# A change to a kernel

A Trainium2 kernel in raw Bass. Each change is traced through the code before it is run; then its result is given, and at the end why.

## The inputs

From the reference program:

~~~python
kernel_name = 'mk_conv_preact_d1_conv_nchw384_r2_6287c4'
_drawn_inputs = setup_inputs
def setup_inputs(seed: int=0):
    np.random.seed(seed)
    _w = jnp.asarray
    def _rec_inputs():
        import jax
        import jax.numpy as jnp
        _gk = jax.random.key(seed)
        x = -0.0001538 + 1 * jax.random.normal(jax.random.fold_in(_gk, 1), (16, 192, 32, 32), jnp.float32)
        return x
    x = _rec_inputs()
    def _L0_conv_setup():
        import jax, jax.numpy as jnp
        import numpy as np
        DIM = 192
        DIM_HEAD = 32
        NUM_HEAD = DIM // DIM_HEAD
        SCALE = DIM_HEAD ** (-0.5)
        key = jax.random.key(seed)
        k1, k2, k3, k4 = jax.random.split(key, 4)
        x = jax.random.normal(k1, (16, DIM, 32, 32), dtype=jnp.float32)
        qkv_w = jax.random.normal(k2, (3 * DIM, DIM), dtype=jnp.float32) * DIM ** (-0.5)
        proj_w = jax.random.normal(k3, (DIM, DIM), dtype=jnp.float32) * DIM ** (-0.5)
        proj_b = jax.random.normal(k4, (DIM,), dtype=jnp.float32) * 0.01
        return {'x': x, 'qkv_w': qkv_w, 'proj_w': proj_w, 'proj_b': proj_b}
    _L0_conv_all = _L0_conv_setup()
    _L0_conv_in = {k: v for k, v in _L0_conv_all.items() if k in ('qkv_w', 'proj_w', 'proj_b')}
    del _L0_conv_all
    return {'x': x, 'L0_conv_qkv_w': _L0_conv_in['qkv_w'], 'L0_conv_proj_w': _L0_conv_in['proj_w'], 'L0_conv_proj_b': _L0_conv_in['proj_b']}
def setup_inputs(seed=0):
    import zlib
    import numpy as np
    out = dict(_drawn_inputs(seed))
    spreads = {}
    factors = {'L0_conv_proj_b': 6.007}
    for name, (base, spread) in spreads.items():
        noise = np.random.default_rng([zlib.crc32(name.encode()), seed]).standard_normal(out[name].shape)
        drawn = base * np.exp(spread * noise) if base else spread * noise
        out[name] = jnp.asarray(drawn.astype(out[name].dtype))
    for name, factor in factors.items():
        out[name] = (out[name] * factor).astype(out[name].dtype)
    return out
~~~

## The kernel

This version passes the check below. Parts that the changes do not touch are left out, as marked.

~~~python
from contextlib import ExitStack
from math import sqrt
import numpy as np
import concourse.bass as bass
from concourse import mybir
F32 = mybir.dt.float32
F16 = mybir.dt.float16
ALU = mybir.AluOpType
ACT = mybir.ActivationFunctionType
AX_X = mybir.AxisListType.X
BATCH = 16
C = 192
H = W = 32
N = H * W
HEADS = 6
D = C // HEADS
GROUPS = 32
GROUP = C // GROUPS
EPS = 1e-5
SCALE = D ** -0.5
P = 128
HALF = 512
HALVES = N // HALF
TILES = N // P
PAIRS = HEADS // 2
SLOTS = PAIRS * TILES
CB = C - P
SCORE_UNITS = 4
SCORE_BANKS = 2
MAX_BANKS = 3
MAX_UNITS = SCORE_UNITS * SLOTS // MAX_BANKS
RING = 4
PAIR_RING = 4
OM = C // 2
STACK = 3 * D
SHIFTED = STACK + 2
SHIFT = 2.0 ** 15
LIMIT = 8192.0
XHAT_MAX = sqrt(GROUP * N)
PROJ_LIMIT = 64.0
LEAD = 12
SHIFT_SLOTS = {5: 1, 13: 2, 21: 0}
STATS_AT = ((16, 1), (16, 3), (17, 1), (17, 3))
AGGREGATE_AT = (20, 2)
MEAN_SLOT, VAR_SLOT = 0, 2
XHAT_AT = ((3, 3), (4, 1), (5, 3), (6, 1), (6, 3), (7, 3), (9, 1), (9, 3))
XLO_SLOTS = (8, 10)
QK_FIRST_SLOTS = (12, 13, 14, 15, 16, 17)
QK_SECOND_SLOTS = (17, 19, 22)
V_SECOND_SLOTS = (14, 15, 18, 20)
V_SLOTS = (7, 8, 11, 14)
QK_SLOTS = (12, 16, 19)
QK_LATE_SLOTS = (3, 4, 6)
PROJ_SLOTS = (17, 18, 20, 22)
EXTRA_SLOTS = (*SHIFT_SLOTS, MEAN_SLOT, VAR_SLOT, *V_SLOTS, *QK_SLOTS, *QK_LATE_SLOTS, *PROJ_SLOTS)
assert len(set(EXTRA_SLOTS)) == len(EXTRA_SLOTS)
STACK_SLOTS = {7: 0, 9: 1, 11: 2}
LOAD_SLOT = 10
PAIR = 2
PAIR_COUNTED = PAIR + 3
PAIRS_A_HEAD = TILES // PAIR
BIAS_SLOT = 9
HEADS_TAKEN = TILES
SUMS_TAKEN = TILES + 4
SUMS_SPREAD = TILES + 5
INVERTED = TILES + 6
INV_SPREAD = TILES + 7
DIVIDED = TILES + 11
MOVED = (23, 22, 22)
COUNT_UNIT, HEADS_UNIT, SUMS_UNIT = 3, 2, 3
STATS = 9
XHAT = 8
LO = 2
MOVE = 16
ATTN_MOVES = 4
STACK_MOVES = 6
class Step:
    def __init__(self, b, at, extras):
        self.b = b
        self.parity = at % 2
        self.attend = 0 <= at < BATCH
        self.follow = 0 <= at + 1 < BATCH
        self.project_in = 0 <= at + 2 < BATCH
        self.take_stats = 0 <= at + 3 < BATCH
        self.tail = 0 <= at - 1 < BATCH
# ... lines 86 to 89 left out
    def extra(self, s):
        if s in SHIFT_SLOTS and (self.follow if SHIFT_SLOTS[s] == 0 else self.attend):
            return "shift", SHIFT_SLOTS[s]
        if self.project_in and s in (MEAN_SLOT, VAR_SLOT):
            return ("mean", 0) if s == MEAN_SLOT else ("var", 0)
        if self.follow and s in self.v_slots:
            return "v", self.v_slots.index(s)
        if self.project_in and s in self.qk_slots:
            return "qk", self.qk_slots.index(s)
        if self.late and s in QK_LATE_SLOTS:
            return "qk", len(QK_SLOTS) + QK_LATE_SLOTS.index(s)
        if self.tail and s in PROJ_SLOTS:
            return "proj", PROJ_SLOTS.index(s)
        return None
    def maxed(self, s):
        if s < SLOTS - LEAD:
            return (self.b, self.parity, s + LEAD) if self.attend else None
        return (self.b + 1, 1 - self.parity, s + LEAD - SLOTS) if self.follow else None
    def shifted(self, pair):
        return (self.b + 1, 1 - self.parity) if pair == 0 else (self.b, self.parity)
    def made(self, i):
        return (self.b + 2, self.parity) if i < len(self.qk_slots) else (self.b + 1, 1 - self.parity)
    def ordinal(self, slot):
        return self.extras + sum(self.extra(s) is not None for s in range(slot))
    def due(self, s, offset, every):
        at = s - offset
        if at % every == 0 and at >= 0 and self.attend:
            return [(self.b, self.parity, at // every)]
        if at % every == 0 and -SLOTS <= at < 0 and self.tail:
            return [(self.b - 1, 1 - self.parity, (at + SLOTS) // every)]
        return []
    def moved(self, s):
        return [x for p in range(PAIRS) for x in self.due(s, MOVED[p], TILES) if x[2] == p]
SPREAD = 4 * HALF // P
SETUP = 19
LOOP_FIRST, LOOP_END = 1, 13
def run_steps(eng, step):
    extras = 0
    for at in range(-3, LOOP_FIRST):
        st = Step(at, at, extras)
        step(st)
        extras = st.ordinal(SLOTS)
    per = Step(LOOP_FIRST, LOOP_FIRST, 0).ordinal(SLOTS)
    with eng.Fori(0, (LOOP_END - LOOP_FIRST) // 2) as i:
        for k in range(2):
            step(Step(2 * i + (LOOP_FIRST + k), LOOP_FIRST + k, 2 * per * i + (extras + per * k)))
    extras += per * (LOOP_END - LOOP_FIRST)
    for at in range(LOOP_END, BATCH + 1):
        st = Step(at, at, extras)
        step(st)
        extras = st.ordinal(SLOTS)
def due(count):
    return not isinstance(count, int) or count > 0
def group_norm_attention(nc, x, qkv_wT, proj_wT, proj_b, group_mean, identity, out):
    with ExitStack() as ctx:
        def sb(name, shape, dt):
            return ctx.enter_context(nc.sbuf_tensor(name, shape, dt))
        def psum(name, shape):
            return ctx.enter_context(nc.psum_tensor(name, shape, F32))
        def sem(name):
            return ctx.enter_context(nc.semaphore(name))
        scores_ps = psum("scores_ps", [P, SCORE_BANKS, HALF])
        max_ps = psum("max_ps", [P, MAX_BANKS, HALF])
        extra_ps = psum("extra_ps", [P, HALF])
        heads_ps = psum("heads_ps", [P, HALF])
        sums_ps = psum("sums_ps", [P, HALF])
        q_stack = sb("q_stack", [P, 2, HEADS, N], F16)
        k_stack = sb("k_stack", [P, 2, HEADS, N], F16)
        v_sb = sb("v_sb", [P, 2, TILES, C], F32)
        probs = sb("probs", [P, 2, RING, N], F32)
        prob_pairs = sb("prob_pairs", [P, 2, PAIR_RING, N], F32)
        xhat_a_hi = sb("xhat_a_hi", [P, 2, N], F16)
        xhat_a_lo = sb("xhat_a_lo", [P, 2, N], F16)
        xhat_b = sb("xhat_b", [P, 2, N], F16)
# ... lines 164 to 168 left out
        sums_sb = sb("sums_sb", [P, HALF], F32)
        sums_spread = sb("sums_spread", [P, SPREAD], F32)
        inv_spread = sb("inv_spread", [P, SPREAD], F32)
        inv_rows = nc.dram_tensor("inv_rows", (4, HALF), F32, kind="Internal").ap()
# ... lines 173 to 177 left out
        attn_a_lo = sb("attn_a_lo", [P, N], F16)
        attn_b = sb("attn_b", [P, N], F16)
        x_res = sb("x_res", [OM, 2, N], F32)
        w_f32 = prob_pairs[:, 0, 0:2, 0:3 * C]
        wp_f32 = prob_pairs[:, 0, 2:4, 0:C]
        w_abs = prob_pairs[:, 1, 0:2, 0:3 * C]
        wp_abs = prob_pairs[:, 1, 2:4, 0:C]
        w_hi = sb("w_hi", [P, 2, 3 * C], F16)
        w_lo = sb("w_lo", [P, 2, 3 * C], F16)
        wp_hi = sb("wp_hi", [P, 2, C], F16)
        wp_lo = sb("wp_lo", [P, 2, C], F16)
        bias = sb("bias", [OM, 2], F32)
# ... lines 190 to 192 left out
        ones = sb("ones", [P, P], F32)
# ... lines 194 to 223 left out
        extra_filled = sem("extra_filled")
        extra_freed = sem("extra_freed")
# ... lines 226 to 229 left out
        shift_moved = sem("shift_moved")
        scores_ready = sem("scores_ready")
        probs_ready = sem("probs_ready")
        pairs_added = sem("pairs_added")
        heads_done = sem("heads_done")
        sums_done = sem("sums_done")
        heads_taken = sem("heads_taken")
        sums_taken = sem("sums_taken")
        sums_spread_out = sem("sums_spread_out")
        inverted = sem("inverted")
        inv_gathered = sem("inv_gathered")
        inv_broadcast = sem("inv_broadcast")
        divided = sem("divided")
        heads_hi_ready = sem("heads_hi_ready")
        heads_lo_ready = sem("heads_lo_ready")
        res_seen = sem("res_seen")
        res_biased = sem("res_biased")
        attn_moved = sem("attn_moved")
        res_loaded = sem("res_loaded")
# ... lines 249 to 251 left out
        def _(sp):
            sp.dma_start(w_f32[:, 0, :], qkv_wT[0:P, :]).then_inc(const_loaded, MOVE)
            for r in range(2):
                sp.dma_start(w_f32[CB * r:CB * (r + 1), 1, :], qkv_wT[P:C, :]).then_inc(const_loaded, MOVE)
            sp.dma_start(wp_f32[:, 0, :], proj_wT[0:P, :]).then_inc(const_loaded, MOVE)
            for r in range(2):
                sp.dma_start(wp_f32[CB * r:CB * (r + 1), 1, :], proj_wT[P:C, :]).then_inc(const_loaded, MOVE)
            sp.dma_start(bias[:, :], proj_b).then_inc(const_loaded, MOVE)
            sp.dma_start(ident[:, :], identity).then_inc(const_loaded, MOVE)
# ... lines 261 to 266 left out
            def load_x(j):
                sp.dma_start(x_sb[:, 0, :], x[j, 0:P, :]).then_inc(x_loaded, MOVE)
                for r in range(2):
                    sp.dma_start(x_sb[CB * r:CB * (r + 1), 1, :], x[j, P:C, :]).then_inc(x_loaded, MOVE)
# ... lines 271 to 278 left out
            def step(st):
                b = st.b
                for s in range(SLOTS):
# ... lines 282 to 285 left out
                    if s in STACK_SLOTS and st.late:
                        sp.wait_ge(extra_freed, st.ordinal(QK_LATE_SLOTS[-1]) + 1)
                        stack_pair(1 - st.parity, STACK_SLOTS[s])
                    if s > 0 and st.extra(s - 1) is not None and st.extra(s - 1)[0] == "shift":
                        p = st.extra(s - 1)[1]
                        j, par = st.shifted(p)
                        sp.wait_ge(shift_step, 2 * (PAIRS * j + p + 1))
                        for part in range(2):
                            sp.dma_start(q_stack[STACK + part:STACK + part + 1, par, 2 * p:2 * p + 2, :],
                                         shift_rows[:, part, :]).then_inc(shift_moved, MOVE)
                    for j, par, p in st.due(s, SUMS_SPREAD, TILES):
                        k = PAIRS * j + p
                        sp.wait_ge(sums_taken, k + 1)
                        sp.dma_start(sums_spread[:, :], sums_sb[0:P:D, :]
                                     ).then_inc(sums_spread_out, MOVE)
                    for j, par, p in st.due(s, INV_SPREAD, TILES):
                        k = PAIRS * j + p
# ... lines 303 to 308 left out
                    for j, par, p in st.moved(s):
                        if p == 0 and st.tail:
                            sp.wait_ge(extra_freed, st.ordinal(PROJ_SLOTS[-1]) + 1)
                        sp.wait_ge(heads_lo_ready, PAIRS * j + p + 1)
                        for half in range(HALVES):
# ... lines 314 to 333 left out
        def _(pe):
# ... lines 335 to 341 left out
            def row_max(st, s, u):
                j, par, s = st.maxed(s)
                p, tile = divmod(s, TILES)
                a, half = divmod(u, 2)
                h = 2 * p + a
                turn, bank = divmod(SCORE_UNITS * s + u, MAX_BANKS)
                g = MAX_UNITS * j + turn
                if tile == 0 and u == 0:
                    pe.wait_ge(stacked[p], MOVE * STACK_MOVES * (j + 1))
                if due(g):
                    pe.wait_ge(max_read[bank], g)
                pe.matmul(max_ps[:, bank, :], q_stack[0:STACK, par, h, P * tile:P * (tile + 1)],
                          k_stack[0:STACK, par, h, HALF * half:HALF * (half + 1)],
                          start=True, stop=True).then_inc(max_filled[bank], 1)
            def fill(st, s, part):
                kind, i = st.extra(s)
                g = st.ordinal(s)
                if part == 0 and due(g):
                    pe.wait_ge(extra_freed, g)
                last = None
                if kind == "shift" and part == 0:
                    pe.wait_ge(neg_max_ready, PAIRS * st.shifted(i)[0] + i + 1)
                    last = pe.transpose(extra_ps[0:2 * TILES, 0:P], neg_max[:, :], ident[:, :])
                elif kind in ("mean", "var") and part == 0:
                    pe.wait_ge(stats_step, STATS * (st.b + 2) + (6 if kind == "mean" else 9))
                    for t in range(2):
                        per_chan = (chan_stats[:, 0, 0:1], chan_stats[0:CB, 1, 0:1]) if kind == "mean" else \
                            (chan_var[:, 0:1], chan_var[0:CB, 1:2])
                        pe.matmul(extra_ps[:, t:t + 1], mean_a[:, t, :], per_chan[0], start=True, stop=False)
                        last = pe.matmul(extra_ps[:, t:t + 1], mean_b[:, t, :], per_chan[1],
                                         start=False, stop=True)
                elif kind == "qk":
                    t, half = divmod(i, 2)
                    j, par = st.made(i)
                    if i == 0 and part == 0:
                        pe.wait_ge(xlo_ready, LO * (j + 1))
                    o, n = slice(P * t, P * (t + 1)), slice(HALF * half, HALF * (half + 1))
                    last = product(part, extra_ps[:, :], w_hi[:, :, o], w_lo[:, :, o], xhat_a_hi[:, par, n],
                                   xhat_a_lo[:, par, n], xhat_b[:, par, n])
                elif kind == "v":
                    par, o = 1 - st.parity, slice(2 * C, 3 * C)
                    n = slice(P * (2 * i + part), P * (2 * i + part + 1))
                    to = extra_ps[:, C * part:C * (part + 1)]
                    pe.matmul(to, xhat_a_hi[:, par, n], w_hi[:, 0, o], start=True, stop=False)
                    pe.matmul(to, xhat_a_hi[:, par, n], w_lo[:, 0, o], start=False, stop=False)
                    pe.matmul(to, xhat_a_lo[:, par, n], w_hi[:, 0, o], start=False, stop=False)
                    pe.matmul(to, xhat_b[:, par, n], w_hi[:, 1, o], start=False, stop=False)
                    second = pe.matmul(to, xhat_b[:, par, n], w_lo[:, 1, o], start=False, stop=True)
                    last = second if part == 1 else None
                elif kind == "proj":
                    t, half = divmod(i, 2)
                    if i == 0 and part == 0:
                        pe.wait_ge(attn_moved, MOVE * ATTN_MOVES * PAIRS * st.b)
                    o, n = slice(OM * t, OM * (t + 1)), slice(HALF * half, HALF * (half + 1))
                    last = product(part, extra_ps[0:OM, :], wp_hi[:, :, o], wp_lo[:, :, o], attn_a_hi[:, n],
                                   attn_a_lo[:, n], attn_b[:, n])
                if last is not None:
                    last.then_inc(extra_filled, 1)
            def product(part, to, hi, lo, a_hi, a_lo, b):
                if part == 0:
                    pe.matmul(to, hi[:, 0, :], a_hi, start=True, stop=False)
                    pe.matmul(to, lo[:, 0, :], a_hi, start=False, stop=False)
                    pe.matmul(to, hi[:, 0, :], a_lo, start=False, stop=False)
                    return None
                pe.matmul(to, hi[:, 1, :], b, start=False, stop=False)
                return pe.matmul(to, lo[:, 1, :], b, start=False, stop=True)
            def score(st, s, u):
# ... lines 409 to 415 left out
                pe.matmul(scores_ps[:, u_bank(s, u), :],
                          k_stack[0:SHIFTED, st.parity, h, P * tile:P * (tile + 1)],
                          q_stack[0:SHIFTED, st.parity, h, HALF * half:HALF * (half + 1)],
                          start=True, stop=True).then_inc(scores_ready, 1)
            def weigh(b, par, s):
                p, tile = divmod(s, TILES)
                pe.wait_ge(probs_ready, SCORE_UNITS * (SLOTS * b + s + 1))
                if tile == 0 and due(PAIRS * b + p):
                    pe.wait_ge(heads_taken, PAIRS * b + p)
                for half in range(HALVES):
                    for a in range(2):
                        at, h = D * (2 * half + a), 2 * p + a
                        last = pe.matmul(heads_ps[at:at + D, :],
                                         v_sb[:, par, tile, D * h:D * (h + 1)],
                                         probs[:, a, s % RING, HALF * half:HALF * (half + 1)],
                                         start=(tile == 0), stop=(tile == TILES - 1))
                last.then_inc(heads_done, 1)
            def count(b, q):
                p, at_pair = divmod(q, PAIRS_A_HEAD)
                pe.wait_ge(pairs_added, 2 * (SLOTS // PAIR * b + q + 1))
                if at_pair == 0 and due(PAIRS * b + p):
                    pe.wait_ge(sums_taken, PAIRS * b + p)
                for half in range(HALVES):
                    for a in range(2):
                        at = D * (2 * half + a)
                        last = pe.matmul(sums_ps[at:at + D, :], ones[:, 0:D],
                                         prob_pairs[:, a, q % PAIR_RING, HALF * half:HALF * (half + 1)],
                                         start=(at_pair == 0), stop=(at_pair == PAIRS_A_HEAD - 1))
                last.then_inc(sums_done, 1)
            pe.wait_ge(setup, SETUP)
            pe.wait_ge(shift_set, 1)
            def step(st):
                for s in range(SLOTS):
                    for u in range(SCORE_UNITS):
                        if st.attend:
                            score(st, s, u)
                        if u == 1:
                            if s == 0 and st.tail:
                                weigh(st.b - 1, 1 - st.parity, SLOTS - 1)
                            elif s > 0 and st.attend:
                                weigh(st.b, st.parity, s - 1)
                        if u >= 2 and st.extra(s) is not None:
                            fill(st, s, u - 2)
                        if u == COUNT_UNIT:
                            for j, par, q in st.due(s, PAIR_COUNTED, PAIR):
                                count(j, q)
                        if st.maxed(s) is not None:
                            row_max(st, s, u)
            run_steps(pe, step)
        @block.scalar
        def _(act):
            def take(st, s):
                kind, i = s > 0 and st.extra(s - 1) or (None, 0)
                if kind in ("qk", "v"):
                    g = st.ordinal(s - 1)
                    act.wait_ge(extra_filled, g + 1)
                if kind == "qk":
                    t, half = divmod(i, 2)
                    if i == 0 and due(st.b + 2):
                        for p in range(PAIRS):
                            act.wait_ge(stacked[p], MOVE * STACK_MOVES * (st.b + 2))
                    nc.scalar.copy(qk_hi[:, t, HALF * half:HALF * (half + 1)],
                                   extra_ps[:, :]).then_inc(qk_hi_ready, 1)
                elif kind == "v":
                    nc.scalar.copy(v_sb[:, 1 - st.parity, 2 * i:2 * i + 2, :].rearrange("p t c -> p (t c)"),
                                   extra_ps[:, 0:2 * C]).then_inc(extra_freed, 1)
            def split_heads(st, s):
                for j, par, p in st.due(s, DIVIDED + 1, TILES):
                    k = PAIRS * j + p
                    act.wait_ge(divided, k + 1)
                    if due(k):
                        act.wait_ge(attn_moved, MOVE * ATTN_MOVES * k)
                    nc.scalar.copy(heads_hi[:, :], heads_out[:, :]).then_inc(heads_hi_ready, 1)
            def normalise(st, k):
                t, hi, half = k // 4, k // 2 % 2, k % 2
                if k == 0:
                    act.wait_ge(rstd_step, 2 * (st.b + 3))
                    if due(st.b + 2):
                        act.wait_ge(xlo_ready, LO * (st.b + 2))
                n = slice(HALF * half, HALF * (half + 1))
                to = (xhat[:, t, n], (xhat_a_hi, xhat_b)[t][:, st.parity, n])[hi]
                nc.scalar.activation(to, x_sb[:, t, n], ACT.Identity, bias=neg_mu_rstd[:, t:t + 1],
                                     scale=rstd[:, t:t + 1]).then_inc(xhat_ready, 1)
            def copy_heads(st, s):
                for j, par, p in st.due(s, HEADS_TAKEN, TILES):
                    k = PAIRS * j + p
                    act.wait_ge(heads_done, TILES * (k + 1))
                    if due(k - 1):
                        act.wait_ge(divided, k - 1)
                    nc.scalar.copy(heads_sb[:, (par + p) % 2, :], heads_ps[:, :]).then_inc(heads_taken, 1)
            def copy_sums(st, s):
                for j, par, p in st.due(s, SUMS_TAKEN, TILES):
                    k = PAIRS * j + p
                    act.wait_ge(sums_done, PAIRS_A_HEAD * (k + 1))
                    if due(k):
                        act.wait_ge(sums_spread_out, MOVE * k)
                    nc.scalar.copy(sums_sb[:, :], sums_ps[:, :]).then_inc(sums_taken, 1)
            def between(st, s, u):
                if u == 1:
                    split_heads(st, s)
                if st.project_in and (s, u) in XHAT_AT:
                    normalise(st, XHAT_AT.index((s, u)))
                if u == HEADS_UNIT:
                    copy_heads(st, s)
                if u == SUMS_UNIT:
                    copy_sums(st, s)
            def step(st):
                for s in range(SLOTS):
                    take(st, s)
                    if st.attend:
                        for u in range(SCORE_UNITS):
                            a, half = divmod(u, 2)
                            g = SCORE_UNITS * (SLOTS * st.b + s) + u
                            if u == 0 and due(SLOTS * st.b + s - RING + 1):
                                act.wait_ge(heads_done, SLOTS * st.b + s - RING + 1)
                                act.wait_ge(pairs_added, 2 * (SLOTS // 2 * st.b + (s - RING) // 2 + 1))
                            act.wait_ge(scores_ready, g + 1)
                            nc.scalar.activation(probs[:, a, s % RING, HALF * half:HALF * (half + 1)],
                                                 scores_ps[:, u_bank(s, u), :], ACT.Exp,
                                                 scale=exp_scale[:, 0:1]).then_inc(probs_ready, 1)
                            between(st, s, u)
                    else:
                        for u in range(SCORE_UNITS):
                            between(st, s, u)
            run_steps(act, step)
        @block.gpsimd
        def _(pool):
            nc.gpsimd.memset(k_stack[STACK:SHIFTED, :, :, :], SHIFT).then_inc(shift_set, 1)
            def step(st):
                for s in range(SLOTS):
                    if st.project_in and s == VAR_SLOT:
                        pool.wait_ge(extra_freed, st.ordinal(s) + 1)
                        nc.gpsimd.tensor_tensor(rstd[:, :], var_eps[:, :], minus_half[:, :],
                                                ALU.pow).then_inc(rstd_step, 1)
                        pool.wait_ge(rstd_step, 2 * (st.b + 2) + 1)
                        nc.gpsimd.tensor_tensor(neg_mu_rstd[:, :], neg_mu[:, :], rstd[:, :],
                                                ALU.mult).then_inc(rstd_step, 1)
                    if st.project_in and s == XLO_SLOTS[0]:
                        pool.wait_ge(xhat_ready, XHAT * (st.b + 2) + XHAT // 2)
                        nc.gpsimd.tensor_tensor(xhat_a_lo[:, st.parity, :], xhat[:, 0, :],
                                                xhat_a_hi[:, st.parity, :], ALU.subtract).then_inc(xlo_ready, 1)
                    if st.project_in and s == XLO_SLOTS[1]:
                        pool.wait_ge(xhat_ready, XHAT * (st.b + 3))
                        if st.attend:
                            pool.wait_ge(pairs_added, 2 * (SLOTS // 2 * st.b + s // 2))
                        else:
                            pool.wait_ge(xlo_ready, 2 * (st.b + 2) + 1)
                        nc.gpsimd.tensor_tensor(xhat_b[CB:P, st.parity, :], xhat[CB:P, 1, :],
                                                xhat_b[CB:P, st.parity, :], ALU.subtract).then_inc(xlo_ready, 1)
                        pool.wait_ge(xlo_ready, 2 * (st.b + 3))
                    for j, par, p in st.due(s, DIVIDED, TILES):
                        k = PAIRS * j + p
                        pool.wait_ge(inv_broadcast, MOVE * (k + 1))
                        if due(k):
                            pool.wait_ge(heads_lo_ready, k)
                        nc.gpsimd.tensor_tensor(heads_out[:, :], heads_sb[:, (par + p) % 2, :], inv_sb[:, :],
                                                ALU.mult).then_inc(divided, 1)
                    for j, par, p in st.due(s, DIVIDED + 2, TILES):
                        k = PAIRS * j + p
                        pool.wait_ge(heads_hi_ready, k + 1)
                        nc.gpsimd.tensor_tensor(heads_lo[:, :], heads_out[:, :], heads_hi[:, :],
                                                ALU.subtract).then_inc(heads_lo_ready, 1)
                    if st.tail and s == BIAS_SLOT:
                        pool.wait_ge(res_loaded, MOVE * st.b)
                        pool.sem_inc(res_seen, 1)
                        for t in range(2):
                            nc.gpsimd.tensor_scalar(x_res[:, t, :], x_res[:, t, :], bias[:, t:t + 1], None,
                                                    ALU.add).then_inc(res_biased, 1)
                    if st.attend and s % 2 == 1:
                        j = s // 2
                        for a in range(2):
                            pool.wait_ge(probs_ready, SCORE_UNITS * (SLOTS * st.b + s) + 2 * (a + 1))
                            counted = SLOTS // PAIR * st.b + j - PAIR_RING + 1
                            if a == 0 and due(counted):
                                pool.wait_ge(sums_done, counted)
                            nc.gpsimd.tensor_tensor(prob_pairs[:, a, j % PAIR_RING, :],
                                                    probs[:, a, (s - 1) % RING, :],
                                                    probs[:, a, s % RING, :], ALU.add).then_inc(pairs_added, 1)
            run_steps(pool, step)
        @block.vector
        def _(dve):
            nc.vector.memset(minus_half[:, :], -0.5)
            nc.vector.memset(ones[:, :], 1.0).then_inc(setup, 1)
            dve.wait_ge(const_loaded, MOVE * 14)
            for t in range(2):
                for w, absolute in ((w_f32, w_abs), (wp_f32, wp_abs)):
                    nc.vector.scalar_tensor_tensor(out=absolute[:, t, :], in0=w[:, t, :], scalar=-1.0,
                                                   in1=w[:, t, :], op0=ALU.mult,
                                                   op1=ALU.max).then_inc(setup, 1)
            dve.wait_ge(l1_ready, 1)
            nc.vector.tensor_reduce(l1_max[:, 0:2], scores_ps[:, 0:2, 0:C], AX_X, ALU.max).then_inc(setup, 1)
            nc.vector.tensor_reduce(l1_max[:, 2:3], max_ps[:, 0, 0:C], AX_X, ALU.max).then_inc(setup, 1)
            nc.vector.tensor_reduce(l1_max[:, 3:4], extra_ps[:, 0:C], AX_X, ALU.max).then_inc(setup, 1)
# ... lines 609 to 638 left out
            def statistics(st):
                dve.wait_ge(stats_step, STATS * (st.b + 3) + 4)
                dve.sem_inc(halves_seen, 1)
                for t in range(2):
                    nc.vector.bn_aggr(chan_stats[:, t, :],
                                      half_stats[:, t, :, :].rearrange("p a b -> p (a b)")).then_inc(stats_step, 1)
            def row_max(st, s, u):
                j, par, s = st.maxed(s)
                p, tile = divmod(s, TILES)
                a, half = divmod(u, 2)
                k = PAIRS * j + p
                turn, bank = divmod(SCORE_UNITS * s + u, MAX_BANKS)
                dve.wait_ge(max_filled[bank], MAX_UNITS * j + turn + 1)
                if tile == 0 and u == 0 and due(k):
                    dve.wait_ge(neg_max_ready, k)
                nc.vector.tensor_reduce(half_max[:, a, tile, half:half + 1], max_ps[:, bank, :], AX_X,
                                        ALU.max).then_inc(max_read[bank], 1)
            def read(st, s):
                kind, i = st.extra(s)
                g = st.ordinal(s)
                if kind == "shift":
                    k = PAIRS * st.shifted(i)[0] + i
                    dve.wait_ge(extra_filled, g + 1)
                    if due(k):
                        dve.wait_ge(shift_moved, MOVE * 2 * k)
                    turned = extra_ps[0:2 * TILES, 0:P]
                    nc.vector.tensor_scalar(shift_rows[:, 0, :], turned, 1.0 / SHIFT, None,
                                            ALU.mult).then_inc(shift_step, 1)
                    dve.wait_ge(shift_step, 2 * k + 1)
                    nc.vector.scalar_tensor_tensor(out=shift_rows[:, 1, :], in0=turned, scalar=1.0 / SHIFT,
                                                   in1=shift_rows[:, 0, :], op0=ALU.mult,
# ... lines 670 to 698 left out
                elif kind == "qk":
# ... lines 700 to 702 left out
                    nc.vector.tensor_tensor(qk_lo[:, t, n], extra_ps[:, :], qk_hi[:, t, n],
                                            ALU.subtract).then_inc(extra_freed, 1)
            def step(st):
                for s in range(SLOTS):
                    for u in range(SCORE_UNITS):
                        if u == 0 and s > 0 and st.extra(s - 1) is not None:
                            read(st, s - 1)
                        if st.take_stats and (s, u) in STATS_AT:
                            half_statistics(st, STATS_AT.index((s, u)))
                        if st.take_stats and (s, u) == AGGREGATE_AT:
                            statistics(st)
                        if st.maxed(s) is not None:
                            row_max(st, s, u)
                    for j, par, p in st.due(s, INVERTED, TILES):
                        k = PAIRS * j + p
                        dve.wait_ge(sums_spread_out, MOVE * (k + 1))
                        if due(k):
                            dve.wait_ge(inv_gathered, MOVE * k)
                        nc.vector.reciprocal(inv_spread[:, :], sums_spread[:, :]).then_inc(inverted, 1)
                    if st.maxed(s) is not None and st.maxed(s)[2] % TILES == TILES - 1:
                        j, par, at = st.maxed(s)
                        for bank in range(MAX_BANKS):
                            dve.wait_ge(max_read[bank], MAX_UNITS * j
                                        + (SCORE_UNITS * (at + 1) - bank + MAX_BANKS - 1) // MAX_BANKS)
                        nc.vector.tensor_reduce(neg_max[:, :],
                                                half_max[:, :, :, :].rearrange("p a t h -> p (a t) h"),
                                                AX_X, ALU.max, negate=True).then_inc(neg_max_ready, 1)
            run_steps(dve, step)
def u_bank(s, u):
    return (SCORE_UNITS * s + u) % SCORE_BANKS
def kernel(x, L0_conv_qkv_w, L0_conv_proj_w, L0_conv_proj_b):
    import concourse.bacc as bacc
# ... lines 735 to 747 left out
    ins = [nc.dram_tensor(name, a.shape, mybir.dt.from_np(a.dtype), kind="ExternalInput").ap()
           for name, a in arrays.items()]
    out = nc.dram_tensor("out", (BATCH, C, N), F32, kind="ExternalOutput").ap()
# ... lines 751 to 754 left out
~~~

## The check

Each version is built for the chip and then run in the instruction-level simulator with its race detector on. The run must end, and the outputs must be finite and agree with the reference within bounds. A version can fail by a data race, a semaphore race, a deadlock, NaN or inf, wrong values, a read of memory that it has not written, or a refusal by the build. The simulator fills memory that was never written with NaN and refuses most reads of bytes that still belong to an earlier tile.

## Change 1, to the kernel above

~~~diff
--- before.py
+++ after.py
@@ -26,11 +26,14 @@
 SLOTS = PAIRS * TILES
 CB = C - P
 SCORE_UNITS = 4
-SCORE_BANKS = 2
+SCORE_BANKS = 3
 MAX_BANKS = 3
 MAX_UNITS = SCORE_UNITS * SLOTS // MAX_BANKS
-RING = 4
-PAIR_RING = 4
+RING = 6
+QUAD = 4
+WIDE = 3 * HALF
+ADDED = 2 * (TILES - 1) + 1
+QUADS = 4
 OM = C // 2
 STACK = 3 * D
 SHIFTED = STACK + 2
@@ -42,7 +45,8 @@
 SHIFT_SLOTS = {5: 1, 13: 2, 21: 0}
 STATS_AT = ((16, 1), (16, 3), (17, 1), (17, 3))
 AGGREGATE_AT = (20, 2)
-MEAN_SLOT, VAR_SLOT = 0, 2
+MEAN_SLOT, VAR_SLOT = 0, 1
+RSTD_SLOT = 2
 XHAT_AT = ((3, 3), (4, 1), (5, 3), (6, 1), (6, 3), (7, 3), (9, 1), (9, 3))
 XLO_SLOTS = (8, 10)
 QK_FIRST_SLOTS = (12, 13, 14, 15, 16, 17)
@@ -51,23 +55,20 @@
 V_SLOTS = (7, 8, 11, 14)
 QK_SLOTS = (12, 16, 19)
 QK_LATE_SLOTS = (3, 4, 6)
-PROJ_SLOTS = (17, 18, 20, 22)
-EXTRA_SLOTS = (*SHIFT_SLOTS, MEAN_SLOT, VAR_SLOT, *V_SLOTS, *QK_SLOTS, *QK_LATE_SLOTS, *PROJ_SLOTS)
+PROJ_SLOTS = (17, 20, 22, 23)
+SUMS_SLOTS = {10: 0, 18: 1, 2: 2}
+EXTRA_SLOTS = (*SHIFT_SLOTS, MEAN_SLOT, VAR_SLOT, *V_SLOTS, *QK_SLOTS, *QK_LATE_SLOTS, *PROJ_SLOTS, *SUMS_SLOTS)
 assert len(set(EXTRA_SLOTS)) == len(EXTRA_SLOTS)
 STACK_SLOTS = {7: 0, 9: 1, 11: 2}
 LOAD_SLOT = 10
-PAIR = 2
-PAIR_COUNTED = PAIR + 3
-PAIRS_A_HEAD = TILES // PAIR
-BIAS_SLOT = 9
+BIAS_AT = ((10, 1), (11, 3))
 HEADS_TAKEN = TILES
-SUMS_TAKEN = TILES + 4
 SUMS_SPREAD = TILES + 5
 INVERTED = TILES + 6
 INV_SPREAD = TILES + 7
 DIVIDED = TILES + 11
 MOVED = (23, 22, 22)
-COUNT_UNIT, HEADS_UNIT, SUMS_UNIT = 3, 2, 3
+HEADS_UNIT = 2
 STATS = 9
 XHAT = 8
 LO = 2
@@ -100,6 +101,8 @@
             return "qk", len(QK_SLOTS) + QK_LATE_SLOTS.index(s)
         if self.tail and s in PROJ_SLOTS:
             return "proj", PROJ_SLOTS.index(s)
+        if s in SUMS_SLOTS and (self.tail if SUMS_SLOTS[s] == PAIRS - 1 else self.attend):
+            return "sums", SUMS_SLOTS[s]
         return None
     def maxed(self, s):
         if s < SLOTS - LEAD:
@@ -107,6 +110,8 @@
         return (self.b + 1, 1 - self.parity, s + LEAD - SLOTS) if self.follow else None
     def shifted(self, pair):
         return (self.b + 1, 1 - self.parity) if pair == 0 else (self.b, self.parity)
+    def summed(self, pair):
+        return (self.b - 1, 1 - self.parity) if pair == PAIRS - 1 else (self.b, self.parity)
     def made(self, i):
         return (self.b + 2, self.parity) if i < len(self.qk_slots) else (self.b + 1, 1 - self.parity)
     def ordinal(self, slot):
@@ -152,12 +157,13 @@
         max_ps = psum("max_ps", [P, MAX_BANKS, HALF])
         extra_ps = psum("extra_ps", [P, HALF])
         heads_ps = psum("heads_ps", [P, HALF])
-        sums_ps = psum("sums_ps", [P, HALF])
         q_stack = sb("q_stack", [P, 2, HEADS, N], F16)
         k_stack = sb("k_stack", [P, 2, HEADS, N], F16)
         v_sb = sb("v_sb", [P, 2, TILES, C], F32)
-        probs = sb("probs", [P, 2, RING, N], F32)
-        prob_pairs = sb("prob_pairs", [P, 2, PAIR_RING, N], F32)
+        probs = sb("probs", [P, RING, WIDE], F32)
+        probs_last = sb("probs_last", [P, 2 * QUAD, HALF], F32)
+        prob_sums = sb("prob_sums", [P, 2, 2 * N], F32)
+        quad_sums = sb("quad_sums", [P, HALF], F32)
         xhat_a_hi = sb("xhat_a_hi", [P, 2, N], F16)
         xhat_a_lo = sb("xhat_a_lo", [P, 2, N], F16)
         xhat_b = sb("xhat_b", [P, 2, N], F16)
@@ -178,10 +184,10 @@
         attn_a_lo = sb("attn_a_lo", [P, N], F16)
         attn_b = sb("attn_b", [P, N], F16)
         x_res = sb("x_res", [OM, 2, N], F32)
-        w_f32 = prob_pairs[:, 0, 0:2, 0:3 * C]
-        wp_f32 = prob_pairs[:, 0, 2:4, 0:C]
-        w_abs = prob_pairs[:, 1, 0:2, 0:3 * C]
-        wp_abs = prob_pairs[:, 1, 2:4, 0:C]
+        w_f32 = probs[:, 0:2, 0:3 * C]
+        wp_f32 = probs[:, 2:4, 0:C]
+        w_abs = probs[:, 0:2, 3 * C:6 * C]
+        wp_abs = probs[:, 2:4, C:2 * C]
         w_hi = sb("w_hi", [P, 2, 3 * C], F16)
         w_lo = sb("w_lo", [P, 2, 3 * C], F16)
         wp_hi = sb("wp_hi", [P, 2, C], F16)
@@ -230,11 +236,10 @@
         shift_moved = sem("shift_moved")
         scores_ready = sem("scores_ready")
         probs_ready = sem("probs_ready")
-        pairs_added = sem("pairs_added")
+        tiles_added = sem("tiles_added")
+        quads_summed = sem("quads_summed")
         heads_done = sem("heads_done")
-        sums_done = sem("sums_done")
         heads_taken = sem("heads_taken")
-        sums_taken = sem("sums_taken")
         sums_spread_out = sem("sums_spread_out")
         inverted = sem("inverted")
         inv_gathered = sem("inv_gathered")
@@ -242,7 +247,6 @@
         divided = sem("divided")
         heads_hi_ready = sem("heads_hi_ready")
         heads_lo_ready = sem("heads_lo_ready")
-        res_seen = sem("res_seen")
         res_biased = sem("res_biased")
         attn_moved = sem("attn_moved")
         res_loaded = sem("res_loaded")
@@ -295,7 +299,7 @@
                                          shift_rows[:, part, :]).then_inc(shift_moved, MOVE)
                     for j, par, p in st.due(s, SUMS_SPREAD, TILES):
                         k = PAIRS * j + p
-                        sp.wait_ge(sums_taken, k + 1)
+                        sp.wait_ge(extra_freed, st.ordinal(s - 3) + 1)
                         sp.dma_start(sums_spread[:, :], sums_sb[0:P:D, :]
                                      ).then_inc(sums_spread_out, MOVE)
                     for j, par, p in st.due(s, INV_SPREAD, TILES):
@@ -395,6 +399,15 @@
                     o, n = slice(OM * t, OM * (t + 1)), slice(HALF * half, HALF * (half + 1))
                     last = product(part, extra_ps[0:OM, :], wp_hi[:, :, o], wp_lo[:, :, o], attn_a_hi[:, n],
                                    attn_a_lo[:, n], attn_b[:, n])
+                elif kind == "sums" and part == 0:
+                    j, par = st.summed(i)
+                    pe.wait_ge(tiles_added, ADDED * (PAIRS * j + i + 1))
+                    for half in range(HALVES):
+                        for a in range(2):
+                            at, u = D * (2 * half + a), 2 * a + half
+                            last = pe.matmul(extra_ps[at:at + D, :], ones[:, 0:D],
+                                             prob_sums[:, (par + i) % 2, HALF * u:HALF * (u + 1)],
+                                             start=True, stop=True)
                 if last is not None:
                     last.then_inc(extra_filled, 1)
             def product(part, to, hi, lo, a_hi, a_lo, b):
@@ -427,21 +440,9 @@
                         at, h = D * (2 * half + a), 2 * p + a
                         last = pe.matmul(heads_ps[at:at + D, :],
                                          v_sb[:, par, tile, D * h:D * (h + 1)],
-                                         probs[:, a, s % RING, HALF * half:HALF * (half + 1)],
+                                         tile_of(probs, probs_last, s, 2 * a + half),
                                          start=(tile == 0), stop=(tile == TILES - 1))
                 last.then_inc(heads_done, 1)
-            def count(b, q):
-                p, at_pair = divmod(q, PAIRS_A_HEAD)
-                pe.wait_ge(pairs_added, 2 * (SLOTS // PAIR * b + q + 1))
-                if at_pair == 0 and due(PAIRS * b + p):
-                    pe.wait_ge(sums_taken, PAIRS * b + p)
-                for half in range(HALVES):
-                    for a in range(2):
-                        at = D * (2 * half + a)
-                        last = pe.matmul(sums_ps[at:at + D, :], ones[:, 0:D],
-                                         prob_pairs[:, a, q % PAIR_RING, HALF * half:HALF * (half + 1)],
-                                         start=(at_pair == 0), stop=(at_pair == PAIRS_A_HEAD - 1))
-                last.then_inc(sums_done, 1)
             pe.wait_ge(setup, SETUP)
             pe.wait_ge(shift_set, 1)
             def step(st):
@@ -454,11 +455,11 @@
                                 weigh(st.b - 1, 1 - st.parity, SLOTS - 1)
                             elif s > 0 and st.attend:
                                 weigh(st.b, st.parity, s - 1)
-                        if u >= 2 and st.extra(s) is not None:
+                        counts = st.extra(s) is not None and st.extra(s)[0] == "sums"
+                        if u == 1 and counts:
+                            fill(st, s, 0)
+                        if u >= 2 and st.extra(s) is not None and not counts:
                             fill(st, s, u - 2)
-                        if u == COUNT_UNIT:
-                            for j, par, q in st.due(s, PAIR_COUNTED, PAIR):
-                                count(j, q)
                         if st.maxed(s) is not None:
                             row_max(st, s, u)
             run_steps(pe, step)
@@ -466,7 +467,7 @@
         def _(act):
             def take(st, s):
                 kind, i = s > 0 and st.extra(s - 1) or (None, 0)
-                if kind in ("qk", "v"):
+                if kind in ("qk", "v", "sums"):
                     g = st.ordinal(s - 1)
                     act.wait_ge(extra_filled, g + 1)
                 if kind == "qk":
@@ -479,6 +480,16 @@
                 elif kind == "v":
                     nc.scalar.copy(v_sb[:, 1 - st.parity, 2 * i:2 * i + 2, :].rearrange("p t c -> p (t c)"),
                                    extra_ps[:, 0:2 * C]).then_inc(extra_freed, 1)
+                elif kind == "sums":
+                    k = PAIRS * st.summed(i)[0] + i
+                    if due(k):
+                        act.wait_ge(sums_spread_out, MOVE * k)
+                    nc.scalar.copy(sums_sb[:, :], extra_ps[:, :]).then_inc(extra_freed, 1)
+            def add_bias(st, t):
+                if t == 0:
+                    act.wait_ge(res_loaded, MOVE * st.b)
+                nc.scalar.activation(x_res[:, t, :], x_res[:, t, :], ACT.Identity,
+                                     bias=bias[:, t:t + 1]).then_inc(res_biased, 1)
             def split_heads(st, s):
                 for j, par, p in st.due(s, DIVIDED + 1, TILES):
                     k = PAIRS * j + p
@@ -503,13 +514,6 @@
                     if due(k - 1):
                         act.wait_ge(divided, k - 1)
                     nc.scalar.copy(heads_sb[:, (par + p) % 2, :], heads_ps[:, :]).then_inc(heads_taken, 1)
-            def copy_sums(st, s):
-                for j, par, p in st.due(s, SUMS_TAKEN, TILES):
-                    k = PAIRS * j + p
-                    act.wait_ge(sums_done, PAIRS_A_HEAD * (k + 1))
-                    if due(k):
-                        act.wait_ge(sums_spread_out, MOVE * k)
-                    nc.scalar.copy(sums_sb[:, :], sums_ps[:, :]).then_inc(sums_taken, 1)
             def between(st, s, u):
                 if u == 1:
                     split_heads(st, s)
@@ -517,8 +521,8 @@
                     normalise(st, XHAT_AT.index((s, u)))
                 if u == HEADS_UNIT:
                     copy_heads(st, s)
-                if u == SUMS_UNIT:
-                    copy_sums(st, s)
+                if st.tail and (s, u) in BIAS_AT:
+                    add_bias(st, BIAS_AT.index((s, u)))
             def step(st):
                 for s in range(SLOTS):
                     take(st, s)
@@ -527,10 +531,14 @@
                             a, half = divmod(u, 2)
                             g = SCORE_UNITS * (SLOTS * st.b + s) + u
                             if u == 0 and due(SLOTS * st.b + s - RING + 1):
+                                was, tile = divmod(s - RING, TILES)
                                 act.wait_ge(heads_done, SLOTS * st.b + s - RING + 1)
-                                act.wait_ge(pairs_added, 2 * (SLOTS // 2 * st.b + (s - RING) // 2 + 1))
+                                act.wait_ge(tiles_added, ADDED * (PAIRS * st.b + was) + 2 * max(tile, 1))
+                            k = PAIRS * st.b + s // TILES
+                            if u == 3 and s % QUAD == 0 and due(k):
+                                act.wait_ge(quads_summed, QUADS * (k - 1) + 2 * (s % TILES // QUAD + 1))
                             act.wait_ge(scores_ready, g + 1)
-                            nc.scalar.activation(probs[:, a, s % RING, HALF * half:HALF * (half + 1)],
+                            nc.scalar.activation(tile_of(probs, probs_last, s, u),
                                                  scores_ps[:, u_bank(s, u), :], ACT.Exp,
                                                  scale=exp_scale[:, 0:1]).then_inc(probs_ready, 1)
                             between(st, s, u)
@@ -543,8 +551,8 @@
             nc.gpsimd.memset(k_stack[STACK:SHIFTED, :, :, :], SHIFT).then_inc(shift_set, 1)
             def step(st):
                 for s in range(SLOTS):
-                    if st.project_in and s == VAR_SLOT:
-                        pool.wait_ge(extra_freed, st.ordinal(s) + 1)
+                    if st.project_in and s == RSTD_SLOT:
+                        pool.wait_ge(extra_freed, st.ordinal(VAR_SLOT) + 1)
                         nc.gpsimd.tensor_tensor(rstd[:, :], var_eps[:, :], minus_half[:, :],
                                                 ALU.pow).then_inc(rstd_step, 1)
                         pool.wait_ge(rstd_step, 2 * (st.b + 2) + 1)
@@ -557,7 +565,8 @@
                     if st.project_in and s == XLO_SLOTS[1]:
                         pool.wait_ge(xhat_ready, XHAT * (st.b + 3))
                         if st.attend:
-                            pool.wait_ge(pairs_added, 2 * (SLOTS // 2 * st.b + s // 2))
+                            was, tile = divmod(s - 1, TILES)
+                            pool.wait_ge(tiles_added, ADDED * (PAIRS * st.b + was) + 2 * tile)
                         else:
                             pool.wait_ge(xlo_ready, 2 * (st.b + 2) + 1)
                         nc.gpsimd.tensor_tensor(xhat_b[CB:P, st.parity, :], xhat[CB:P, 1, :],
@@ -575,22 +584,26 @@
                         pool.wait_ge(heads_hi_ready, k + 1)
                         nc.gpsimd.tensor_tensor(heads_lo[:, :], heads_out[:, :], heads_hi[:, :],
                                                 ALU.subtract).then_inc(heads_lo_ready, 1)
-                    if st.tail and s == BIAS_SLOT:
-                        pool.wait_ge(res_loaded, MOVE * st.b)
-                        pool.sem_inc(res_seen, 1)
-                        for t in range(2):
-                            nc.gpsimd.tensor_scalar(x_res[:, t, :], x_res[:, t, :], bias[:, t:t + 1], None,
-                                                    ALU.add).then_inc(res_biased, 1)
-                    if st.attend and s % 2 == 1:
-                        j = s // 2
-                        for a in range(2):
-                            pool.wait_ge(probs_ready, SCORE_UNITS * (SLOTS * st.b + s) + 2 * (a + 1))
-                            counted = SLOTS // PAIR * st.b + j - PAIR_RING + 1
-                            if a == 0 and due(counted):
-                                pool.wait_ge(sums_done, counted)
-                            nc.gpsimd.tensor_tensor(prob_pairs[:, a, j % PAIR_RING, :],
-                                                    probs[:, a, (s - 1) % RING, :],
-                                                    probs[:, a, s % RING, :], ALU.add).then_inc(pairs_added, 1)
+                    for j, par, p in st.due(s, TILES, TILES):
+                        k = PAIRS * j + p
+                        last = prob_sums[:, (par + p) % 2, WIDE:WIDE + HALF]
+                        pool.wait_ge(quads_summed, QUADS * (k + 1))
+                        nc.gpsimd.tensor_tensor(last, last, quad_sums[:, :], ALU.add).then_inc(tiles_added, 1)
+                    if st.attend and s % TILES != 0:
+                        p, tile = divmod(s, TILES)
+                        k = PAIRS * st.b + p
+                        for n, cols in enumerate((slice(0, N), slice(N, WIDE))):
+                            to = prob_sums[:, (st.parity + p) % 2, cols]
+                            pool.wait_ge(probs_ready, SCORE_UNITS * (SLOTS * st.b + s) + n + 2)
+                            if tile == 1:
+                                if n == 0 and due(k - 1):
+                                    pool.wait_ge(extra_filled, st.ordinal(TILES * p))
+                                before = probs[:, (s - 1) % RING, cols]
+                            else:
+                                pool.wait_ge(tiles_added, ADDED * k + 2 * (tile - 2) + n + 1)
+                                before = to
+                            nc.gpsimd.tensor_tensor(to, before, probs[:, s % RING, cols],
+                                                    ALU.add).then_inc(tiles_added, 1)
             run_steps(pool, step)
         @block.vector
         def _(dve):
@@ -653,6 +666,20 @@
                     dve.wait_ge(neg_max_ready, k)
                 nc.vector.tensor_reduce(half_max[:, a, tile, half:half + 1], max_ps[:, bank, :], AX_X,
                                         ALU.max).then_inc(max_read[bank], 1)
+            def sum_quads(st, s, u):
+                for g in range(2):
+                    for j, par, p in st.due(s, QUAD * (g + 1), TILES):
+                        k = PAIRS * j + p
+                        n = slice(N // 4 * (u // 2), N // 4 * (u // 2 + 1))
+                        if u == 1:
+                            dve.wait_ge(probs_ready, SCORE_UNITS * (SLOTS * j + TILES * p + QUAD * (g + 1)))
+                            if g == 0 and due(k - 1):
+                                dve.wait_ge(extra_filled, st.ordinal(TILES * p))
+                            if g == 1 and due(k):
+                                dve.wait_ge(tiles_added, ADDED * k)
+                        to = quad_sums[:, n] if g == 1 else prob_sums[:, (par + p) % 2, WIDE:WIDE + HALF][:, n]
+                        nc.vector.tensor_reduce(to, probs_last[:, QUAD * g:QUAD * (g + 1), n].rearrange("p t n -> p n t"),
+                                                AX_X, ALU.add).then_inc(quads_summed, 1)
             def read(st, s):
                 kind, i = st.extra(s)
                 g = st.ordinal(s)
@@ -713,6 +740,8 @@
                             statistics(st)
                         if st.maxed(s) is not None:
                             row_max(st, s, u)
+                        if u % 2 == 1:
+                            sum_quads(st, s, u)
                     for j, par, p in st.due(s, INVERTED, TILES):
                         k = PAIRS * j + p
                         dve.wait_ge(sums_spread_out, MOVE * (k + 1))
@@ -728,6 +757,8 @@
                                                 half_max[:, :, :, :].rearrange("p a t h -> p (a t) h"),
                                                 AX_X, ALU.max, negate=True).then_inc(neg_max_ready, 1)
             run_steps(dve, step)
+def tile_of(probs, probs_last, s, u):
+    return probs_last[:, s % (2 * QUAD), :] if u == 3 else probs[:, s % RING, HALF * u:HALF * (u + 1)]
 def u_bank(s, u):
     return (SCORE_UNITS * s + u) % SCORE_BANKS
 def kernel(x, L0_conv_qkv_w, L0_conv_proj_w, L0_conv_proj_b):
~~~

### Trace

1. The diff, hunk by hunk.
 - Constants: `SCORE_BANKS` 2→3, `RING` 4→6. `VAR_SLOT` 2→1, `RSTD_SLOT = 2`. `PROJ_SLOTS` (17,18,20,22)→(17,20,22,23). New `SUMS_SLOTS`.
 - `Step.extra` and `summed`: a "sums" kind in the shared `extra_ps` sequence.
 - Tensors: `sums_ps` and `prob_pairs` go; `probs` is reshaped; `probs_last`, `prob_sums` and `quad_sums` arrive; the weight staging now aliases `probs`.
 - Semaphores: `tiles_added` and `quads_summed` replace `pairs_added`, `sums_done`, `sums_taken`; `res_seen` goes.
 - SP: the spread waits on `extra_freed`.
 - PE: `fill` for "sums" at u=1; `count` removed; `weigh` reads `tile_of`.
 - ACT: the "sums" copy, `add_bias`, new ring waits; `copy_sums` removed.
 - Pool: tile additions, final addition, rstd now at `RSTD_SLOT`; bias addition removed.
 - DVE: `sum_quads` at odd u.

2. PSUM: 3 score banks, 3 max, 1 extra, 1 heads: 8 of 8. `u_bank` gives (4s+u)%3, and 96 units a step is a multiple of 3, so the bank is the same in every step. The waits in `score` are left out.

3. SBUF: do the new buffers fit? `probs` 36864, `probs_last` 16384, `prob_sums` 16384, `quad_sums` 2048: 71680 bytes against 65536 before, so 6144 more. The stacks (49152), `v_sb` (12288) and xhat halves (12288) bring 145408. Taking shapes from use: x_sb and xhat 16384, qk_hi and qk_lo 12288, heads buffers 8192, inv_sb and sums_sb 4096, spreads 128, attention 6144, x_res 8192, weights 6144, and identity, means and ones 3072. That gives 210048, plus roughly 1 KiB of small tensors. The usable size the Trainium skill states is about 208 KiB, 212992 bytes. It fits narrowly, but several declarations are left out, so this stays an estimate.

4. Staging aliases: `w_abs` ends at column 1152 of 1536, `wp_abs` at 384; rows 0:2 and 2:4 are disjoint. ACT's first exp waits on `scores_ready`, and PE issues scores only after `pe.wait_ge(setup, SETUP)`. The rest of the setup counting is left out.

5. `probs` ring: at b=0, s=6, ACT waits `heads_done` ≥ 1 and `tiles_added` ≥ 0+2·max(0,1)=2, which is slot 0 consumed by the tile 1 additions. At b=1, s=0, `divmod(-6, 8)` = (-1, 2), so the wait is 15·(3-1)+4=34: two pairs (30) plus tiles 1 and 2 of the third. That is slot 18's consumption exactly.

6. `probs_last` has 8 entries. At s=8, u=3, k=1: `quads_summed` ≥ 0+2=2, the first quad of pair 0. At s=12: ≥ 4. `heads_done` covers the matmul reads, since at s=8 it requires 3 and slot 0 is weighed first. Ordered.

7. Does one pair add 15 to `tiles_added`? Tiles 1 to 7 give 14, and the addition at `st.due(s, TILES, TILES)` gives 1; `ADDED` = 2·7+1 = 15. DVE gives 2 increments per quad, 4 per pair, equal to `QUADS`. For pair 0, DVE sums at s=4 and s=8, Pool finishes at s=8 on `quads_summed` ≥ 4, PE fills at s=10 on ≥ 15.

8. Can `prob_sums` be overwritten while PE reads it? Pair k reuses pair k-2's buffer. p=0 waits `extra_filled` ≥ ordinal(0), after last step's slot 18; p=1 waits ordinal(8), past slot 2; p=2 waits ordinal(16), past slot 10. Each covers the sums fill concerned. `quad_sums` is guarded by `tiles_added` ≥ 15k. Both closed by those waits.

9. Mean and variance: DVE reads slot 0 at s=1 and slot 1 at s=2; Pool at s=2 waits `st.ordinal(VAR_SLOT) + 1`. PE's variance fill at s=1 waits for slot 0's release, which DVE gives without needing later PE work.

10. Sums spread: s=13, 21 and 5 minus 3 are 10, 18 and 2, the sums slots. ACT's `take` at s=11, 19 and 3 does the copy and one `extra_freed` increment. `add_bias` keeps the `res_loaded` wait and both `res_biased` increments.

11. Extra slots: all 22 are distinct. Does every occupied slot get its release? DVE dispatches with `if u == 0 and s > 0 and st.extra(s - 1) is not None: read(st, s - 1)` for s in 0..23, so it serves slots 0 to 22. ACT's `take` uses `st.extra(s - 1)` with the same range, and handles only qk, v and sums.

12. Slot 23 was empty before: the old largest slot was 22, both in `PROJ_SLOTS` and in `QK_SECOND_SLOTS`. Now `PROJ_SLOTS.index(23)` = 3, and for any step with `tail`, `extra(23)` returns ("proj", 3). PE does run it: `fill(st, s, u - 2)` at s=23, u=2 and u=3, ending with `extra_filled` +1.

13. Is there any other reader of slot 23? At the next step, s=0 fails `s > 0`, and ACT's `s > 0 and ...` yields (None, 0). After the slot loop DVE's `step` ends, with its whole body printed. Part of `read` is left out, but it is not called for slot 23. Pool cannot read PSUM, and neither can DMA, per the Trainium skill. No printed line releases that fill, and the left-out bodies on SP cannot evacuate PSUM.

14. Consequence, followed in numbers. The first tail step is at=1, the first trip of `Fori`. Let its slot 23 have ordinal G. Slots before it can bring `extra_freed` to G; the release to G+1 is never issued. At at=2, slot 0 ("mean", since `project_in` holds), PE runs `pe.wait_ge(extra_freed, g)` with g = G+1. It stops there. All later fills sit behind it in PE's program order, so no later release can make up the count.

15. A second waiter confirms it: SP at s=23 of at=1 meets `st.moved` with p=0 and `st.tail`, and waits `extra_freed` ≥ `st.ordinal(PROJ_SLOTS[-1]) + 1` = G+1, which is equally unreachable. That also holds back the attention moves for image 1. Scores and exps then run out of fresh PE work, and all engines come to rest on waits.

16. Could something else fail earlier, at at=-3 to 0? The rings, sums and releases traced above are ordered there, and no proj slot is active before at=1. The sums matmuls target four separate 32-partition quadrants, each with `start=True`, so none clears another's columns.

17. Weighing: the space estimate is narrow but under the limit, and the new buffers' ordering holds. The missing consumer for slot 23 is certain on every schedule, from the first step with `tail`. The forecast is a hang, with PE and SP waiting for `extra_freed` to reach a value nobody supplies.

Verdict before the run: it deadlocks (chance of passing: 4 in 100).

### Result

The version deadlocked.

~~~text
DeadlockException: Deadlock detected!
simulate(): machine quiescent with 8 timeline(s) still parked — deadlock:
  Core 0: PE waits for ACT, ACT waits for PE.
  The program has branches, so an instruction said to be still to come may never run.
  Core 0: PE is stuck at I-11907 (FusedRegOps, just before kernel.py:374): extra_freed (Sem117) is 56 and must be >= 57. ACT I-5820 (TensorCopy, kernel.py:487) adds 1 on each pass of its loop, and ACT is stuck in that loop at I-6504; 90 more instructions would add to it.
  Core 0: ACT is stuck at I-6504 (Activation, kernel.py:541): scores_ready (Sem125) is 195 and must be >= 196. PE I-1494 (Matmult, kernel.py:429) adds 1 on each pass of its loop, and PE is stuck in that loop at I-11907; 479 more instructions would add to it.
  Core 0: PL is stuck at I-8720 (TensorTensor, kernel.py:591): quads_summed (Sem128) is 23 and must be >= 24. DVE I-10125 (TensorReduce, kernel.py:681) adds 1 on each pass of its loop, and DVE is stuck in that loop at I-10631; 61 more instructions would add to it.
  Core 0: DVE is stuck at I-10631 (TensorReduce, kernel.py:667): max_filled2 (Sem112) is 80 and must be >= 81. PE I-1537 (Matmult, kernel.py:357) adds 1 on each pass of its loop, and PE is stuck in that loop at I-11907; 143 more instructions would add to it.
  Core 0: SP is stuck at I-287 (EventSemaphore, just before kernel.py:322): extra_freed (Sem117) is 56 and must be >= 57. ACT I-5
~~~

## Trying a fix

Step 14 found this fault: PE and SP need `extra_freed` at 57 and it stays 56, because no engine releases slot 23. A repair must put every projection where `read` reaches it. Slot 15 is free, and keeps the last projection at 22, before SP's wait at 23.

~~~diff
--- before.py
+++ after.py
@@ -56,5 +56,5 @@
 QK_SLOTS = (12, 16, 19)
 QK_LATE_SLOTS = (3, 4, 6)
-PROJ_SLOTS = (17, 20, 22, 23)
+PROJ_SLOTS = (15, 17, 20, 22)
 SUMS_SLOTS = {10: 0, 18: 1, 2: 2}
 EXTRA_SLOTS = (*SHIFT_SLOTS, MEAN_SLOT, VAR_SLOT, *V_SLOTS, *QK_SLOTS, *QK_LATE_SLOTS, *PROJ_SLOTS, *SUMS_SLOTS)
~~~

All four projection slots now have a DVE read in the following slot. The new risk is the earlier start: PE at 15 needs the last attention moves, which SP issues at 14 after Pool's `heads_lo` at 13. ACT adds the bias at 10 and 11, before DVE's read at 16. No buffer grows, and slot 15 was unused in tail steps. Left-out SP stores and races hidden behind the hang remain the doubt. Chance of passing: 84 in 100.

The patched version failed with a data race.

~~~text
RaceCondition: Single-core race (core 0)
WRITE(inv_sb) without proper synchronization with prior op READ(inv_sb) which is Pool instruction #870, but this WRITE is only synchronized with Pool instructions through #865. The current op is SDMA packets on HWDGE queue of SP (qSPDynamicHW) engines 0,1,2,3 (#795 on engine 0).
Prior Instruction I-9568 :  PL TensorTensor wait:S[heads_lo_ready]>=45 out=[dt.float32@heads_out_set:[[512, 128], [1, 512]]] in=[dt.float32@heads_sb_set+512:[[1024, 128], [1, 512]], dt.float32@inv_sb_set:[[512, 128], [1, 512]]] op=AluOpType.mult  update:S[divided]++1
[cut]
~~~

### A second try, on top of the first

The first fault is gone: the run passed its hang and reached image 15, where a race it hid shows. The wait `heads_lo_ready` ≥ 45 marks Pool's divide for k=45 (image 15, pair 0), at slot 19. SP's next write of `inv_sb`, for k=46, belongs to INV_SPREAD, slot 23; SP meets pair 0's `heads_lo_ready` wait only afterwards. Before, SP waited for `sums_taken` at slot 21, and ACT's copy came at slot 20, u=3, after `split_heads` had waited on `divided` at u=1. Now `SUMS_SLOTS` puts that copy in `take` at slot 19, before `split_heads`. Step at=15 has no `follow`, so no slot-21 shift orders it either. The message is cut after the prior instruction. SP needs `divided` ≥ k before refilling `inv_sb`; waiting there covers every pair and keeps the new sums slots.

~~~diff
--- before.py
+++ after.py
@@ -305,4 +305,6 @@
                     for j, par, p in st.due(s, INV_SPREAD, TILES):
                         k = PAIRS * j + p
+                        if due(k):
+                            sp.wait_ge(divided, k)
                         sp.wait_ge(inverted, k + 1)
                         sp.dma_start(inv_rows[:, :].rearrange("g (q n) -> (g q) n", n=SPREAD),
~~~

The wait counts divides 0 to k-1, so every earlier reader of `inv_sb` has finished. Divide k needs this broadcast, so its increment comes after the wait. Pool reaches divide k-1 four slots before SP's wait, which adds no cycle. Images before 15 raised no race, and few transfers remain. What is left is another ordering that the old copy at slot 20 gave, or a store in left-out lines. Chance of passing: 85 in 100.

The patched version passed the check.

The run confirms both hunks together. The first hunk alone failed with the race, the second was not tried alone, and the version was not run on a chip. Slot 15 restores a reader for every projection, and the `divided` wait cures the race. It adds an ordering only for pair 1's refill at slot 23: before the refills for pairs 0 and 2, SP already meets a `heads_lo_ready` wait that covers the last divide. The first projection now follows the last attention move by one slot instead of three. That `inv_sb` is written in the `INV_SPREAD` loop rests on left-out lines and is likely.

## Why change 1 failed

The rule for the hang is in the code: DVE calls `read(st, s - 1)` under `s > 0` and ACT's `take` looks back likewise, so a step serves slots 0 to 22. Before the change no extra slot lay beyond 22.

The race has its own rule. A buffer that one engine reads may be refilled by another only after its last reader is known to be done, directly or through a chain of waits. The old chain ran through a copy that ACT made after a wait on `divided`. Moving the copy ahead of that wait broke it.

A chip would hang as well: the awaited increment is never issued, and the Trainium skill's guide to debugging hangs lists unsatisfiable semaphore waits among the usual causes.

The trace in hindsight. The forecast of a hang was right, and steps 11 to 15 decided it. The build reached simulation, which settles the space doubt of step 3, and the run got past the steps that step 16 cleared.

The trace named no second fault, and there was one. Step 10 placed ACT's sums copy at s=3, 11 and 19 but did not ask what the old copy, one slot later, had ordered for SP. Step 8 checked the new buffers only; `inv_sb`, whose declaration the diff leaves alone, was the one left exposed. The patched version ran all images, so the ordering in steps 5 to 8 has now been exercised in full.

To carry over. When a change moves work to the last slot of a step whose consumers look back with `extra(s - 1)` under `s > 0`, check that some iteration still reads that slot and issues its release. When it moves a copy earlier, check which waits stood before the copy and who relied on them, above all in the last step, where other work no longer orders the engines.
